# A change to a kernel

A Trainium2 kernel in raw Bass. Each change is traced through the code before it is run; then its result is given, and at the end why.

## The inputs

From the reference program:

~~~python
kernel_name = 'mk_adj_preln_d1_adj_r2_9347f2'
_drawn_inputs = setup_inputs
def setup_inputs(seed: int=0):
    np.random.seed(seed)
    _w = jnp.asarray
    def _rec_inputs():
        import jax
        import jax.numpy as jnp
        _gk = jax.random.key(seed)
        x = 7.22e-05 + 1 * jax.random.normal(jax.random.fold_in(_gk, 1), (32, 256, 512), jnp.float32)
        _a = jax.random.bernoulli(jax.random.fold_in(_gk, 2), 0.0078125, (32, 256, 256))
        _a = jnp.logical_or(_a, jnp.swapaxes(_a, -1, -2))
        _a = jnp.logical_or(_a, jnp.eye(256, dtype=bool))
        _af = _a.astype(jnp.float32)
        _af = _af * jax.random.uniform(jax.random.fold_in(_gk, 3), (32, 256, 256), jnp.float32, 0.05, 4.42607)
        adj = _af
        return (x, adj)
    x, adj = _rec_inputs()
    def _L0_gnn_setup():
        import jax, jax.numpy as jnp
        import numpy as np
        NUM_HEADS = 16
        key = jax.random.key(seed)
        ks = jax.random.split(key, 7)
        B, N, D = (16, 256, 512)
        return {'x': jax.random.normal(ks[0], (B, N, D), dtype=jnp.float32), 'spatial_encoding': jax.random.normal(ks[1], (B, N, N), dtype=jnp.float32), 'edge_encoding': jax.random.normal(ks[2], (B, N, N), dtype=jnp.float32), 'Wq': jax.random.normal(ks[3], (D, D), dtype=jnp.float32) * D ** (-0.5), 'Wk': jax.random.normal(ks[4], (D, D), dtype=jnp.float32) * D ** (-0.5), 'Wv': jax.random.normal(ks[5], (D, D), dtype=jnp.float32) * D ** (-0.5), 'Wo': jax.random.normal(ks[6], (D, D), dtype=jnp.float32) * D ** (-0.5)}
    _L0_gnn_all = _L0_gnn_setup()
    _L0_gnn_in = {k: v for k, v in _L0_gnn_all.items() if k in ('Wq', 'Wk', 'Wv', 'Wo')}
    del _L0_gnn_all
    return {'x': x, 'adj': adj, 'L0_gnn_Wq': _L0_gnn_in['Wq'], 'L0_gnn_Wk': _L0_gnn_in['Wk'], 'L0_gnn_Wv': _L0_gnn_in['Wv'], 'L0_gnn_Wo': _L0_gnn_in['Wo']}
def setup_inputs(seed=0):
    import zlib
    import numpy as np
    out = dict(_drawn_inputs(seed))
    spreads = {}
    factors = {'L0_gnn_Wq': 3.433, 'L0_gnn_Wk': 3.386}
    for name, (base, spread) in spreads.items():
        noise = np.random.default_rng([zlib.crc32(name.encode()), seed]).standard_normal(out[name].shape)
        drawn = base * np.exp(spread * noise) if base else spread * noise
        out[name] = jnp.asarray(drawn.astype(out[name].dtype))
    for name, factor in factors.items():
        out[name] = (out[name] * factor).astype(out[name].dtype)
    return out
~~~

## The kernel

This version passes the check below. Parts that the changes do not touch are left out, as marked.

~~~python
# ... lines 1 to 4 stand in the diff
F32 = mybir.dt.float32
F16 = mybir.dt.float16
I32 = mybir.dt.int32
ACT = mybir.ActivationFunctionType
ALU = mybir.AluOpType
AX = mybir.AxisListType
NB, N, D, H = 32, 256, 512, 16
HD = D // H
P = 128
NU = N // P
NC = D // P
HC = P // HD
NK = 3
# ... lines 18 to 20 left out
DOWN = 2.0 ** -19
UP = H_UP + W_UP - 19
K_UP = 16.0 * D ** -0.5
K_SUM_DOWN = 1.0 / N
# ... lines 25 to 31 stand in the diff
    def __init__(self, i, off, prev, cur, nxt):
        self.i, self.off = i, off
        self.prev, self.cur, self.nxt = prev, cur, nxt
        self.first = i == 0 and off == -1 if isinstance(i, int) else False
    def batch(self, d):
        return 2 * self.i + (self.off + d)
    def par(self, d):
        return (self.off + d) % 2
    def half(self, d):
        return self.i + (self.off + d) // 2
    def has(self, d):
        return {-1: self.prev, 0: self.cur, 1: self.nxt}[d]
    def uses(self, j):
        return self.prev if j in (4, 5) else self.nxt
def emit(nc, x_d, adj_d, wq_d, wk_d, wv_d, wo_d, out_d):
# ... lines 47 to 50 left out
    with ctx:
        def sb(name, shape, dt=F32):
            return ctx.enter_context(nc.sbuf_tensor(name, shape, dt))
        def sem(name):
            return ctx.enter_context(nc.semaphore(name))
        ident = sb("ident", [P, P])
        head_mask = sb("head_mask", [P, HC])
        w_nat = sb("w_nat", [P, 4, NC, D])
        w_hi = sb("w_hi", [P, 4, NC, D], F16)
        w_lo = sb("w_lo", [P, 4, NC, D], F16)
# ... lines 61 to 71 left out
        xs = sb("xs", [P, 2, NU, D])
        xn = sb("xn", [P, NU, D])
        x_res = sb("x_res", [P, 2, NU, D])
# ... lines 75 to 81 stand in the diff
        var_s = sb("var_s", [P, NU])
        rstd = sb("rstd", [P, NU])
        minus_half = sb("minus_half", [P, NU])
        ht_hi = sb("ht_hi", [P, 2, NC, N], F16)
        ht_lo = sb("ht_lo", [P, 2, NC, N], F16)
        q_hi = sb("q_hi", [P, NC, N], F16)
        q_lo = sb("q_lo", [P, NC, N], F16)
        k_hi = sb("k_hi", [P, NC, N], F16)
        k_lo = sb("k_lo", [P, NC, N], F16)
        k_sum = sb("k_sum", [P, NC])
        k_diag = sb("k_diag", [P, NC, HC], F16)
        q_stack = sb("q_stack", [NK * HD, 2, HC, NC, N], F16)
        k_stack = sb("k_stack", [NK * HD, 2, HC, NC, N], F16)
        v_sb = sb("v_sb", [P, 2, NU, D])
        logits = sb("logits", [P, 4, NU, N])
        probs = sb("probs", [P, 4, NU, N])
        row_min = sb("row_min", [P, 2, NU, H])
# ... lines 99 to 105 stand in the diff
        o_norm = sb("o_norm", [P, 2, N])
        probs_t = sb("probs_t", [P, 2, NY, NU, N])
        p16 = sb("p16", [P, NX, 2, NU * N], F16)
        pt16 = sb("pt16", [P, 2, NX, 4 * NU, P], F16)
        v16 = sb("v16", [P, 2, 2, NX, NU, NC, HD], F16)
# ... lines 111 to 117 stand in the diff
        waits_met = sem("waits_met")
        w_in = [sem(f"w_in{w}") for w in range(4)]
        x_in = [sem(f"x_in{i}") for i in range(2)]
# ... lines 121 to 124 left out
        k_stacked = [sem(f"k_stacked{j}") for j in range(HC)]
# ... lines 126 to 138 left out
        stat_step = sem("stat_step")
        ln_stats = sem("ln_stats")
# ... lines 141 to 148 left out
        pj_hi = sem("pj_hi")
        pj_taken = [sem(f"pj_taken{i}") for i in range(2)]
        k_diag_ready = sem("k_diag_ready")
        scores_ready = sem("scores_ready")
# ... lines 153 to 166 stand in the diff
        norm_taken = sem("norm_taken")
        o_ready = sem("o_ready")
        o_hi_ready = sem("o_hi_ready")
        o_split = sem("o_split")
        def need(eng, s, value):
            if isinstance(value, int) and value <= 0:
                return
            eng.wait_ge(s, value)
        def settle(eng):
            eng.sem_inc(waits_met, 1)
        def by_dma(h):
            return NX * (h // HC) + XJ.index(h % HC)
        def by_pe(h):
            return NY * (h // HC) + YJ.index(h % HC)
        def turned_before(t, d, h):
# ... lines 182 to 187 stand in the diff
            return (NJ // 2) * t.batch(1) + (j // 2 + 1)
        def full_step(t, j):
            if t.nxt:
                return 3 if j == 3 and not t.prev else 1
            return {4: 5, 5: 3}[j]
        def taken_step(t, j):
            if t.nxt:
                return 2 if j in (2, 3) and not t.prev else 1
            return 4
        def bank_free_at(t, j):
            return pj_taken_at(t, j) - (1 if t.nxt else 3)
        def aux_at(t, k):
            return 3 * t.batch(1) + (k + 3)
        def head(t, s):
# ... lines 202 to 212 stand in the diff
        def pair(i):
            a = Slot(i, 1, True, True, True)
            return a, Slot(i, 2, True, True, True)
        last = Slot(0, NB - 1, True, True, False)
        tail = Slot(0, NB, True, False, False)
        LOOPS = (NB - 2) // 2
        def run(eng, slot):
            slot(first)
            slot(second)
# ... lines 222 to 224 left out
            slot(last)
            slot(tail)
        block = ctx.enter_context(nc.Block())
        @block.sync
        def _(sp):
            def load_w(w, w_d):
                sp.dma_start(w_nat[:, w], w_d.rearrange("(o p) k -> p o k", p=P)).then_inc(w_in[w], 16)
            sp.dma_start(xs[:, 0], xv[0]).then_inc(x_in[0], 16)
# ... lines 233 to 235 left out
            sp.dma_start(xs[:, 1], xv[1]).then_inc(x_in[1], 16)
            sp.dma_start(adj_raw[:, 0], av[0]).then_inc(adj_in[0], 16)
            load_w(3, wo_d)
            for i in range(2):
                sp.sem_inc(out_done[i], 16 * NU)
            def stack(t, dst, blk, part, j, signal):
# ... lines 242 to 248 stand in the diff
                settle(sp)
                need(sp, pv_done, NC * t.batch(0) + (c - 1))
                settle(sp)
                sp.dma_start_transpose(pt16[:, c % 2, k], p16[:, k].rearrange("p l n -> p (l n)"))\
# ... lines 253 to 259 stand in the diff
                        need(sp, adj_scaled, t.batch(1))
                        need(sp, adj_checked, t.batch(1))
                        sp.dma_start(adj_raw[:, t.par(2)], av[wrap(t, 2)]).then_inc(adj_in[t.par(2)], 16)
                    if s == 0 and t.cur:
                        sp.wait_ge(out_done[t.par(0)], 16 * NU * t.half(0) + 16 * NU)
                        sp.dma_start(x_res[:, t.par(0)], xv[t.batch(0)]).then_inc(xres_in[t.par(0)], 16)
                    if s in (5, 6) and t.nxt:
                        if s == 5:
                            need(sp, scores_ready, H * t.batch(0))
                        sp.wait_ge(pj_hi, 4 * t.batch(1) + 2)
                        for j in range(HC):
                            stack(t, q_stack, s - 5, q_hi, j, q_stacked)
                    if s == 7 and t.nxt:
                        for g in range(2):
# ... lines 274 to 287 stand in the diff
            def wrap(t, d):
                b = t.batch(d)
                return b % NB
            run(sp, slot)
            for i in range(2):
                sp.wait_ge(out_done[i], 16 * NU * (NB // 2 + 1))
                sp.wait_ge(x_in[i], 16 * (NB // 2 + 1))
                sp.wait_ge(adj_in[i], 16 * (NB // 2 + (i == 0)))
        @block.gpsimd
        def _(pool):
# ... lines 298 to 305 left out
            def layernorm(t, d):
                pool.wait_ge(ln_stats, NU * (t.batch(d) + 1))
                g.tensor_tensor(rstd[:], var_s[:], minus_half[:], ALU.pow).then_inc(rstd_ready, 1)
                pool.wait_ge(rstd_ready, t.batch(d) + 1)
                if d == 2:
                    pool.wait_ge(aux_full, aux_at(t, 1) - 3 if not t.first else 2)
                settle(pool)
                for u in range(NU):
                    g.tensor_scalar(xn[:, u, :], xs[:, t.par(d), u, :], neg_mean[:, u:u + 1],
                                    rstd[:, u:u + 1], ALU.add, ALU.mult).then_inc(xn_ready, 1)
            layernorm(first, 1)
            def scale_adj(t):
                pool.wait_ge(adj_in[t.par(1)], 16 * t.half(1) + 16)
                need(pool, logits_ready, NU * H * t.batch(0))
                settle(pool)
                g.tensor_scalar(adj_s[:, t.par(1)], adj_raw[:, t.par(1)], adj_scale[:, 0:1], 1.0,
                                ALU.mult, ALU.mult).then_inc(adj_scaled, 1)
            def split_probs(t, s):
                d, h = head(t, s)
                if d is None or h % HC not in XJ:
                    return
                k = XJ.index(h % HC)
                pool.wait_ge(p_hi, NC * NX * t.batch(d) + by_dma(h) + 1)
                settle(pool)
                g.tensor_tensor(p16[:, k, 1], probs[:, h % 4].rearrange("p u n -> p (u n)"), p16[:, k, 0],
                                ALU.subtract).then_inc(p_split, 1)
            def take_o(t, d, c):
                pool.wait_ge(o_hi_ready, NC * t.batch(d) + (c + 1))
                settle(pool)
                g.tensor_tensor(o_lo[:, t.par(d), c, :], o_norm[:, c % 2], o_hi[:, t.par(d), c, :],
                                ALU.subtract).then_inc(o_split, 1)
            def split_v(t):
                for u in range(NU):
                    pool.wait_ge(pj_taken[u], (NJ // 2) * (t.batch(0) + 1))
                need(pool, pv_done, NC * (t.batch(0) - 1) + 1)
                settle(pool)
                for k, j in enumerate(XJ):
                    v_of = v_sb[:, t.par(0)].rearrange("p u (c j d) -> p u c j d", c=NC, j=HC)[:, :, :, j, :]
                    n = 2 * NX * t.batch(0) + 2 * k
                    g.tensor_scalar(v16[:, t.par(0), 0, k], v_of, 1.0, 1.0, ALU.mult, ALU.mult).then_inc(v16_ready, 1)
                    pool.wait_ge(v16_ready, n + 1)
                    settle(pool)
                    g.tensor_tensor(v16[:, t.par(0), 1, k], v_of, v16[:, t.par(0), 0, k], ALU.subtract)\
                     .then_inc(v16_ready, 1)
            def slot(t):
                if t.first:
                    pool.wait_ge(scales_ready, 2)
# ... lines 353 to 368 stand in the diff
                         .then_inc(k_diag_ready, 1)
            run(pool, slot)
        @block.scalar
        def _(act):
# ... lines 373 to 377 left out
            def take_weight(w, kc, bank):
                act.wait_ge(wt_ready, NC * w + kc + 1)
                a.activation(w_hi[:, w, kc, :], ps[:, bank, :], ACT.Copy, scale=w_scale[:, w:w + 1])\
                 .then_inc(wt_hi_taken, 1)
            def take_h(t, d, k, full):
                act.wait_ge(aux_full, full)
                a.activation(ht_hi[:, t.par(d), 2 * k:2 * k + 2, :],
                             ps[:, AUX_BANK, :].rearrange("p (c n) -> p c n", c=2), ACT.Relu)\
                 .then_inc(aux_hi, 1)
            take_h(first, 1, 0, 1)
            take_weights(0)
            take_h(first, 1, 1, 2)
            take_weights(1)
            def exp_rows(t, s):
                d, h = head(t, s)
# ... lines 393 to 402 stand in the diff
                d, h = head(t, s)
                if d is None or h % HC not in XJ:
                    return
                c, k = h // HC, XJ.index(h % HC)
                act.wait_ge(probs_ready, H * t.batch(d) + (h + 1))
                need(act, pt16_in[(c + 1) % 2][k], 16 * (2 * t.batch(d) + (c + 1) // 2))
                a.activation(p16[:, k, 0], probs[:, h % 4].rearrange("p u n -> p (u n)"), ACT.Copy)\
                 .then_inc(p_hi, 1)
            def take_probs_t(t, s):
                d, h = head(t, s)
                if d is None or h % HC not in YJ:
                    return
# ... lines 415 to 422 stand in the diff
                a.activation(norm_t[:], ps[:, PV_BANK, N:2 * N], ACT.Copy).then_inc(norm_taken, 1)
            def take_o(t, d, c):
                act.wait_ge(o_ready, NC * t.batch(d) + (c + 1))
                if c == 0:
                    act.wait_ge(pj_full, NJ * t.batch(d) + 6)
                a.activation(o_hi[:, t.par(d), c, :], o_norm[:, c % 2], ACT.Copy).then_inc(o_hi_ready, 1)
            def take_q(t, g):
                act.wait_ge(pj_full, pj_full_at(t, g))
                if g == 0:
                    need(act, q_stacked, 16 * NK * HC * t.batch(1))
                    if not t.first:
                        act.wait_ge(aux_full, aux_at(t, 2) - 3)
                a.activation(q_hi[:, 2 * g:2 * g + 2, :],
                             ps[:, PJ_BANK + g, :].rearrange("p (c n) -> p c n", c=2), ACT.Copy,
                             scale=-DOWN).then_inc(pj_hi, 1)
            def take_k(t, g):
                act.wait_ge(pj_full, pj_full_at(t, 2 + g))
                if g == 0:
                    need(act, scores_ready, H * t.batch(0) + HC if t.cur else 0)
                for c in range(2):
                    e = a.activation(k_hi[:, 2 * g + c, :], ps[:, PJ_BANK + g, N * c:N * c + N], ACT.Copy,
                                     scale=DOWN, accum_out=k_sum[:, 2 * g + c:2 * g + c + 1])
                e.then_inc(pj_hi, 1)
            def take_v(t, d, u):
                act.wait_ge(pj_full, NJ * t.batch(d) + (7 + u))
                if u == 0:
                    need(act, pv_done, NC * t.batch(d - 1))
                a.activation(v_sb[:, t.par(d), u, :], ps[:, PJ_BANK + u, :], ACT.Copy, scale=DOWN)\
# ... lines 451 to 475 stand in the diff
                    if t.first and s == 8:
                        take_weights(2)
                    if t is second and s - 1 in range(WO_STEP, WO_STEP + NC):
# ... lines 479 to 484 stand in the diff
            v = nc.vector
            v.memset(w_up[:], 2.0 ** W_UP).then_inc(consts_dve, 1)
            v.memset(head_mask[:], 0.0).then_inc(consts_dve, 1)
            dve.wait_ge(consts_dve, 2)
            v.memset(w_up[:, 1:2], K_UP * 2.0 ** W_UP).then_inc(consts_dve, 1)
# ... lines 490 to 508 stand in the diff
                dve.wait_ge(w_in[w], 16)
                v.tensor_reduce(out=w_max[:, w:w + 1], in_=w_nat[:, w].rearrange("p o k -> p (o k)"),
                                axis=AX.X, op=ALU.max, apply_absolute_value=True).then_inc(w_max_found, 1)
            def weight_row_max(w):
                dve.wait_ge(w_row_turned, w + 1)
                v.reduce_max(w_row_max[0:1, w:w + 1], ps[0:1, max_bank(w), 0:P], AX.X).then_inc(w_row_max_found, 1)
            def weight_scale(w):
                one, step = slice(w, w + 1), 3 * w
                dve.wait_ge(w_top_found, w + 1)
                v.tensor_scalar(w_top[:, one], ps[:, max_bank(w), TOP_COL + w:TOP_COL + w + 1],
                                2.0 ** (-20 if w < 2 else -60), None, ALU.max).then_inc(scale_step, 1)
                dve.wait_ge(scale_step, step + 1)
                v.tensor_scalar(w_pow[:, one].bitcast(I32), w_top[:, one].bitcast(I32), 0x7F800000, None,
                                ALU.bitwise_and).then_inc(scale_step, 1)
                dve.wait_ge(scale_step, step + 2)
                v.reciprocal(w_inv[:, one], w_pow[:, one]).then_inc(scale_step, 1)
                dve.wait_ge(scale_step, step + 3)
                if w == 1:
                    v.tensor_scalar(sigma[:], w_pow[:, 0:1], w_pow[:, 1:2], 2.0 ** -(2 * UP + 4),
                                    ALU.mult, ALU.mult)
                    v.tensor_scalar(adj_scale[:], w_inv[:, 0:1], w_inv[:, 1:2], -2.0 * 2.0 ** (2 * UP + 4),
                                    ALU.mult, ALU.mult)
                if w == 3:
                    v.tensor_scalar(out_scale[:], w_pow[:, 2:3], w_pow[:, 3:4], 2.0 ** -(UP + W_UP),
                                    ALU.mult, ALU.mult)
                v.tensor_tensor(w_scale[:, one], w_inv[:, one], w_up[:, one], ALU.mult)\
# ... lines 535 to 539 left out
            def weight_chunk_rest(w, kc, bank):
                dve.wait_ge(wt_hi_taken, NC * w + kc + 1)
                v.scalar_tensor_tensor(out=w_lo[:, w, kc, :], in0=ps[:, bank, :],
                                       scalar=w_scale[:, w:w + 1], in1=w_hi[:, w, kc, :],
                                       op0=ALU.mult, op1=ALU.subtract).then_inc(wt_taken, 1)
            def take_h(t, d, k, n_hi):
                dve.wait_ge(aux_hi, n_hi)
                two = ps[:, AUX_BANK, :].rearrange("p (c n) -> p c n", c=2)
# ... lines 548 to 554 stand in the diff
            weight_max(0)
            weight_row_max(0)
            weight_scale(0)
            take_h(first, 1, 0, 1)
# ... lines 559 to 561 left out
            take_h(first, 1, 1, 2)
            weight_scale(1)
            weight_rest(1)
            def logit_rows(t, s):
                d, h = head(t, s)
                if d is None:
                    return
                dve.wait_ge(scores_ready, H * t.batch(d) + (h + 1))
                if h == 0:
                    dve.wait_ge(adj_scaled, t.batch(d) + 1)
# ... lines 572 to 589 stand in the diff
                dve.wait_ge(probs_ready, H * t.batch(d) + HC * (c + 1))
                need(dve, norm_turned, NC * t.batch(d) + (c - 1))
                settle(dve)
                hs, n = slice(HC * c, HC * c + HC), NC * t.batch(d) + c
                v.reciprocal(recip[:], row_sum[:, t.par(d), :, hs]).then_inc(norm_step, 1)
                v.scalar_tensor_tensor(out=some[:], in0=row_min[:, t.par(d), :, hs], scalar=0.0,
# ... lines 596 to 598 left out
                settle(dve)
                wide = [P, NU, HC, HD]
                v.tensor_tensor(norm[:, c % 2].rearrange("p u (j d) -> p u j d", j=HC),
                                recip[:].unsqueeze(3).broadcast_to(wide), some[:].unsqueeze(3).broadcast_to(wide),
                                ALU.mult).then_inc(norm_ready, 1)
            def take_o(t, d, c):
                dve.wait_ge(norm_taken, NC * t.batch(d) + (c + 1))
                dve.wait_ge(pv_done, NC * t.batch(d) + (c + 1))
                need(dve, o_split, NC * t.batch(d) + (c - 1))
                settle(dve)
                v.tensor_tensor(o_norm[:, c % 2], ps[:, PV_BANK, 0:N], norm_t[:], ALU.mult).then_inc(o_ready, 1)
            def take_qk(t, j):
                dve.wait_ge(pj_hi, 4 * t.batch(1) + (j + 1))
                g = j % 2
                hi, lo = (q_hi, q_lo) if j < 2 else (k_hi, k_lo)
                v.scalar_tensor_tensor(out=lo[:, 2 * g:2 * g + 2, :].rearrange("p c n -> p (c n)"),
                                       in0=ps[:, PJ_BANK + g, :], scalar=-DOWN if j < 2 else DOWN,
                                       in1=hi[:, 2 * g:2 * g + 2, :].rearrange("p c n -> p (c n)"),
                                       op0=ALU.mult, op1=ALU.subtract).then_inc(pj_taken[g], taken_step(t, j))
            def check_adj(t):
                dve.wait_ge(adj_in[t.par(1)], 16 * t.half(1) + 16)
                v.tensor_reduce(out=adj_max[:, t.par(1), :], in_=adj_raw[:, t.par(1)], axis=AX.X, op=ALU.max,
                                apply_absolute_value=True).then_inc(adj_checked, 1)
            def test_rows(t):
                dve.wait_ge(aux_full, aux_at(t, 2))
                dve.wait_ge(adj_checked, t.batch(1) + 1)
                v.scalar_tensor_tensor(out=some_qk[:, t.par(1)],
                                       in0=ps[:, AUX_BANK, 0:NU * H].rearrange("p (u h) -> p u h", u=NU),
                                       scalar=0.0,
                                       in1=adj_max[:, t.par(1), :].unsqueeze(2).broadcast_to([P, NU, H]),
# ... lines 629 to 633 left out
            def residual(t, u):
                dve.wait_ge(pj_full, pj_full_at(t, 4 + u))
                dve.wait_ge(xres_in[t.par(-1)], 16 * t.half(-1) + 16)
                v.scalar_tensor_tensor(out=x_res[:, t.par(-1), u, :], in0=ps[:, PJ_BANK + u, :],
                                       scalar=out_scale[:, 0:1], in1=x_res[:, t.par(-1), u, :],
# ... lines 639 to 668 stand in the diff
                    if t.first:
                        if s == 3:
# ... lines 671 to 677 left out
                    if t is second:
# ... lines 679 to 689 left out
        def _(pe):
            mm, tr = nc.tensor.matmul, nc.tensor.transpose
# ... lines 692 to 708 left out
            def turn_max(w):
                pe.wait_ge(w_max_found, w + 1)
                need(pe, scale_step, 3 * w)
                if w == 3:
                    pe.wait_ge(aux_taken, aux_at(first, 2))
                tr(ps[0:1, max_bank(w), 0:P], w_max[:, w:w + 1], ident[:]).then_inc(w_row_turned, 1)
# ... lines 715 to 719 left out
            def turn_last_weights(kc):
                if kc < 2:
                    pe.wait_ge(pj_taken[kc], bank_free_at(second, 4 + kc))
# ... lines 723 to 762 left out
            def project_last(t, d, c):
                pe.wait_ge(o_split, NC * t.batch(d) + (c + 1))
                for u in range(NU):
                    if c == 0:
                        pe.wait_ge(pj_taken[u], bank_free_at(tail, 4 + u))
                    for k, (a, b) in enumerate(THREE):
                        m = mm(ps[:, PJ_BANK + u, :], O[a][:, t.par(d), c, P * u:P * u + P], W[b][:, 3, c, :],
                               start=(c == 0 and k == 0), stop=(c == NC - 1 and k == len(THREE) - 1))
                    if c == NC - 1:
                        m.then_inc(pj_full, full_step(tail, 4 + u))
            def project(t, s):
                j, part = s // 2, s % 2
                if not t.uses(j) or t is tail:
                    return
                if part == 0:
                    need(pe, pj_taken[j % 2], bank_free_at(t, j))
                    if j == 0:
                        pe.wait_ge(aux_taken, 2 if t.first else aux_at(t, 1) - 3)
                    if j == 4:
                        pe.wait_ge(o_split, NC * t.batch(0))
                    if t.first and j in (0, 2, 6):
                        pe.wait_ge(wt_taken, NC * (1 + {0: 0, 2: 1, 6: 2}[j]))
                    if t is second and j in (6, 7):
                        pe.wait_ge(wt_taken, NC * 3 + NC - 7 + j)
                products = part_products(t, j)
                half = len(products) // 2
                for o, l, r, start, stop in products[half * part:half * part + half]:
                    m = mm(o, l, r, start=start, stop=stop)
                if part == 1:
                    m.then_inc(pj_full, full_step(t, j))
            def scores(t, s):
                d, h = head(t, s)
                if d is None:
                    return
                c, j = h // HC, h % HC
                if h == 0:
# ... lines 799 to 807 stand in the diff
                d, h = head(t, s)
                if d is None or h % HC not in YJ:
# ... lines 810 to 819 stand in the diff
                pe.wait_ge(norm_ready, NC * t.batch(d) + (c + 1))
                need(pe, o_ready, NC * t.batch(d) + c)
                if t is second and c == 0:
                    pe.wait_ge(scale_step, 3 * 2 + 1)
                for u in range(NU):
                    m = tr(ps[:, PV_BANK, N + P * u:N + P * u + P],
                           norm[:, c % 2, u, :], ident[:])
                m.then_inc(norm_turned, 1)
# ... lines 828 to 835 stand in the diff
                        pe.wait_ge(pj_taken[u], (NJ // 2) * (t.batch(d) + 1))
                    pe.wait_ge(v16_ready, 2 * NX * (t.batch(d) + 1))
                for mh in range(NU):
                    for j in range(HC):
                        o = ps[HD * j:HD * j + HD, PV_BANK, 0:N]
                        if j in YJ:
                            h = HC * c + j
                            m = mm(o, v_sb[:, t.par(d), mh, HD * h:HD * h + HD],
                                   probs_t[:, c % 2, YJ.index(j), mh, :], start=(mh == 0), stop=(mh == NU - 1))
                            continue
                        k = XJ.index(j)
                        for i, (a, b) in enumerate(THREE):
                            m = mm(o, v16[:, t.par(d), a, k, mh, c, :],
                                   pt16[:, c % 2, k, 2 * NU * b + mh:2 * NU * b + mh + NU + 1:NU, :],
                                   start=(mh == 0 and i == 0), stop=(mh == NU - 1 and i == len(THREE) - 1))
                m.then_inc(pv_done, 1)
            def row_test(t):
                pe.wait_ge(k_diag_ready, t.batch(1) + 1)
                pe.wait_ge(aux_taken, aux_at(t, 2) - 1)
                for u in range(NU):
                    for c in range(NC):
                        m = mm(ps[:, AUX_BANK, H * u + HC * c:H * u + HC * c + HC],
                               q_hi[:, c, P * u:P * u + P], k_diag[:, c, :], start=True, stop=True)
                m.then_inc(aux_full, 1)
            def slot(t):
                for s in range(H):
                    if t.first:
# ... lines 863 to 867 left out
                    if t is second:
# ... lines 869 to 872 left out
                        if s == 7:
                            pe.wait_ge(scale_step, 3 * 3 + 1)
# ... lines 875 to 886 stand in the diff
                        project(t, s + 4)
                    turn_probs(t, s)
                    if t.nxt:
# ... lines 890 to 900 stand in the diff
                    if t.cur and s >= 4 and s % 4 == 2:
# ... lines 902 to 911 stand in the diff
    import numpy as _np
    import concourse.bacc as _bacc
    from concourse import mybir as _mybir
    from concourse.bass_utils import run_bass_kernel_spmd as _run
# ... lines 916 to 924 left out
~~~

## The check

Each version is built for the chip and then run in the instruction-level simulator with its race detector on. The run must end, and the outputs must be finite and agree with the reference within bounds. A version can fail by a data race, a semaphore race, a deadlock, NaN or inf, wrong values, a read of memory that it has not written, or a refusal by the build. The simulator fills memory that was never written with NaN and refuses most reads of bytes that still belong to an earlier tile.

## Change 1, to the kernel above

~~~diff
--- before.py
+++ after.py
@@ -1,4 +1,3 @@
-import math
 import concourse.bass as bass
 from concourse import mybir
 from contextlib import ExitStack
@@ -25,7 +24,7 @@
 XJ = (0, 2)
 YJ = tuple(j for j in range(HC) if j not in XJ)
 NX, NY = len(XJ), len(YJ)
-EXP_UP = 14.0 * math.log(2.0)
+S_OF = (0, 1, 2) * 5 + (1,)
 JOBS = ("q01", "q23", "k01", "k23", "o0", "o1", "v0", "v1")
 NJ = len(JOBS)
 class Slot:
@@ -75,7 +74,6 @@
         adj_raw = sb("adj_raw", [P, 2, NU, N])
         adj_s = sb("adj_s", [P, 2, NU, N])
         adj_max = sb("adj_max", [P, 2, NU])
-        x_sum = sb("x_sum", [P, NU])
         stats = sb("stats", [P, NU, 6])
         mean_var = sb("mean_var", [P, NU, 2])
         neg_mean = sb("neg_mean", [P, NU])
@@ -99,7 +97,6 @@
         row_sum = sb("row_sum", [P, 2, NU, H])
         some_qk = sb("some_qk", [P, 2, NU, H])
         some = sb("some", [P, NU, HC])
-        exp_bias = sb("exp_bias", [P, 4, NU])
         recip = sb("recip", [P, NU, HC])
         norm = sb("norm", [P, 2, NU, P])
         norm_t = sb("norm_t", [P, N])
@@ -111,7 +108,7 @@
         o_hi = sb("o_hi", [P, 2, NC, N], F16)
         o_lo = sb("o_lo", [P, 2, NC, N], F16)
         ps = ctx.enter_context(nc.psum_tensor("ps", [P, 8, 512], F32))
-        S_BANK, PT_BANK, PV_BANK, PJ_BANK, AUX_BANK = 0, 2, 4, 5, 7
+        S_BANK, PT_BANK, PV_BANK, PJ_BANK, AUX_BANK = 0, 3, 4, 5, 7
         W_BANKS, TOP_COL = 4, P
         def max_bank(w):
             return PV_BANK if w < 3 else AUX_BANK
@@ -153,14 +150,13 @@
         logits_ready = sem("logits_ready")
         probs_ready = sem("probs_ready")
         pt_full = sem("pt_full")
-        pt_taken = [sem(f"pt_taken{i}") for i in range(2)]
+        pt_taken = sem("pt_taken")
         pv_done = sem("pv_done")
         p_hi = sem("p_hi")
         p_split = sem("p_split")
         pt16_in = [[sem(f"pt16_in{i}{k}") for k in range(NX)] for i in range(2)]
         v16_ready = sem("v16_ready")
         rows_tested = sem("rows_tested")
-        bias_ready = sem("bias_ready")
         norm_step = sem("norm_step")
         norm_ready = sem("norm_ready")
         norm_turned = sem("norm_turned")
@@ -182,6 +178,9 @@
             if h % HC in XJ:
                 return p_split, NC * NX * t.batch(d) + by_dma(h) - NX + 1
             return pt_full, NC * NY * t.batch(d) + by_pe(h) - NY + 1
+        def bank_user_before(h):
+            heads = [g for g in range(h - H, h) if S_OF[g % H] == S_OF[h]]
+            return heads[-1]
         def pj_full_at(t, j):
             return NJ * t.batch(1) + (j + 1)
         def pj_taken_at(t, j):
@@ -202,11 +201,13 @@
             d = s // H
             return (d, s % H) if t.has(d) else (None, None)
         def turn_h_steps(t):
-            return (9, 12) if t.first else (7, 10)
+            return (9, 12) if t.first else (7, 10) if t is second else (6, 9)
+        def round_h_steps(t):
+            return (9, 12) if t.first else (8, 11) if t is second else (7, 10)
         def take_h_steps(t):
-            return (9, 12) if t.first else (8, 11)
+            return (9, 12) if t.first or t is second else (8, 12)
         def residual_steps(t):
-            return (6, 8) if t is last else (10, 12)
+            return (6, 8) if t is last else (11, 13)
         WO_STEP = 7
         first = Slot(0, -1, False, False, True)
         second = Slot(0, 0, False, True, True)
@@ -242,7 +243,7 @@
                 sp.dma_start(dst[HD * blk:HD * blk + HD, t.par(1), j],
                              part[HD * j:HD * j + HD]).then_inc(signal, 16)
             def turn(t, h):
-                if not t.cur or h % HC not in XJ:
+                if not t.cur or h < 0 or h % HC not in XJ:
                     return
                 c, k = h // HC, XJ.index(h % HC)
                 sp.wait_ge(p_split, NC * NX * t.batch(0) + by_dma(h) + 1)
@@ -253,7 +254,7 @@
                   .then_inc(pt16_in[c % 2][k], 16)
             def slot(t):
                 for s in range(H):
-                    turn(t, s)
+                    turn(t, s - 1)
                     if s == 0 and t.nxt:
                         sp.wait_ge(xn_ready, NU * t.batch(2))
                         sp.dma_start(xs[:, t.par(3)], xv[wrap(t, 3)]).then_inc(x_in[t.par(3)], 16)
@@ -274,14 +275,18 @@
                             sp.wait_ge(pj_taken[g], pj_taken_at(t, g))
                         for j in range(HC):
                             stack(t, q_stack, 2, q_lo, j, q_stacked)
-                    if s in (9, 10, 11, 12) and t.nxt:
-                        if s == 9:
-                            for g in range(2):
-                                sp.wait_ge(pj_taken[g], pj_taken_at(t, 2 + g))
-                        for blk, part in enumerate((k_hi, k_lo, k_hi)):
-                            stack(t, k_stack, blk, part, s - 9, k_stacked[s - 9])
-                    if s in (13, 14) and t.prev:
-                        u = s - 13
+                    if s in (9, 11) and t.nxt:
+                        sp.wait_ge(pj_hi, 4 * t.batch(1) + 4)
+                        for j in (s - 9, s - 8):
+                            for blk in (0, 2):
+                                stack(t, k_stack, blk, k_hi, j, k_stacked[j])
+                    if s in (10, 12) and t.nxt:
+                        for g in range(2):
+                            sp.wait_ge(pj_taken[g], pj_taken_at(t, 2 + g))
+                        for j in (s - 10, s - 9):
+                            stack(t, k_stack, 1, k_lo, j, k_stacked[j])
+                    if s in (14, 15) and t.prev:
+                        u = s - 14
                         sp.wait_ge(pj_taken[u], pj_taken_at(t, 4 + u))
                         sp.dma_start(ov[t.batch(-1)][:, u, :], x_res[:, t.par(-1), u, :])\
                           .then_inc(out_done[t.par(-1)], 16)
@@ -353,16 +358,16 @@
                 for s in range(H):
                     if s == 0 and t.nxt:
                         scale_adj(t)
-                    if s == 2 and t.cur:
+                    split_probs(t, s)
+                    if s == 1 and t.cur:
                         split_v(t)
-                    if s in (0, 4) and t.prev:
+                    if s == 2 and t.nxt:
+                        layernorm(t, 2)
+                    if s in (2, 6) and t.prev:
                         take_o(t, -1, NC - 2 + s // 4)
-                    if s % 4 == 0 and s >= 8 and t.cur:
+                    if s in (10, 14) and t.cur:
                         take_o(t, 0, s // 4 - 2)
-                    split_probs(t, s + 1)
-                    if s == 4 and t.nxt:
-                        layernorm(t, 2)
-                    if s == 9 and t.nxt:
+                    if s == 10 and t.nxt:
                         pool.wait_ge(pj_hi, 4 * t.batch(1) + 4)
                         g.tensor_tensor(k_diag[:], k_sum[:].unsqueeze(2).broadcast_to([P, NC, HC]),
                                         head_mask[:].unsqueeze(1).broadcast_to([P, NC, HC]), ALU.mult)\
@@ -393,10 +398,10 @@
                 if d is None:
                     return
                 need(act, *turned_before(t, d, h))
-                act.wait_ge(bias_ready, H * t.batch(d) + (h + 1))
                 for u in range(NU):
+                    act.wait_ge(logits_ready, NU * H * t.batch(d) + (NU * h + u + 1))
                     e = a.activation(probs[:, h % 4, u, :], logits[:, h % 4, u, :], ACT.Exp,
-                                     bias=exp_bias[:, h % 4, u:u + 1], scale=-1.0,
+                                     bias=row_min[:, t.par(d), u, h:h + 1], scale=-1.0,
                                      accum_out=row_sum[:, t.par(d), u, h:h + 1])
                 e.then_inc(probs_ready, 1)
             def round_probs(t, s):
@@ -415,8 +420,8 @@
                 c, k, n = h // HC, YJ.index(h % HC), by_pe(h)
                 act.wait_ge(pt_full, NC * NY * t.batch(d) + n + 1)
                 need(act, pv_done, NC * t.batch(d) + (c - 1))
-                a.activation(probs_t[:, c % 2, k], ps[:, PT_BANK + n % 2, :].rearrange("p (m n) -> p m n", m=NU),
-                             ACT.Copy).then_inc(pt_taken[n % 2], 1)
+                a.activation(probs_t[:, c % 2, k], ps[:, PT_BANK, :].rearrange("p (m n) -> p m n", m=NU),
+                             ACT.Copy).then_inc(pt_taken, 1)
             def take_norm(t, d, c):
                 act.wait_ge(norm_turned, NC * t.batch(d) + (c + 1))
                 need(act, o_ready, NC * t.batch(d) + c)
@@ -451,25 +456,24 @@
                  .then_inc(pj_taken[u], 1)
             def slot(t):
                 for s in range(H):
-                    if s == 2 and t.prev:
+                    if s == 1 and t.prev:
                         take_norm(t, -1, NC - 1)
-                    if s % 4 == 2 and s >= 4 and t.cur:
+                    if s % 4 == 1 and s >= 5 and t.cur:
                         take_norm(t, 0, s // 4 - 1)
-                    if s in (0, 4) and t.prev:
-                        take_o(t, -1, NC - 2 + s // 4)
-                    if s % 4 == 0 and s >= 8 and t.cur:
-                        take_o(t, 0, s // 4 - 2)
-                    take_probs_t(t, s - 1)
-                    round_probs(t, s + 1)
-                    if s == 0 and t.cur:
-                        take_v(t, 0, 1)
                     if t.nxt:
                         if s in (2, 4):
                             take_q(t, s // 2 - 1)
                         if s in (6, 8):
                             take_k(t, s // 2 - 3)
-                        if s in take_h_steps(t):
-                            k = take_h_steps(t).index(s)
+                    if s in (1, 5) and t.prev:
+                        take_o(t, -1, NC - 2 + s // 4)
+                    if s in (9, 13) and t.cur:
+                        take_o(t, 0, s // 4 - 2)
+                    if s == 0 and t.cur:
+                        take_v(t, 0, 1)
+                    if t.nxt:
+                        if s in round_h_steps(t):
+                            k = round_h_steps(t).index(s)
                             take_h(t, 2, k, aux_at(t, k))
                         if s == 14:
                             take_v(t, 1, 0)
@@ -479,6 +483,8 @@
                         kc = s - 1 - WO_STEP
                         take_weight(3, kc, PJ_BANK + kc % 2)
                     exp_rows(t, s + 2)
+                    round_probs(t, s + 1)
+                    take_probs_t(t, s - 1)
             run(act, slot)
         @block.vector
         def _(dve):
@@ -490,19 +496,18 @@
             for j in range(HC):
                 v.memset(head_mask[HD * j:HD * j + HD, j:j + 1], K_SUM_DOWN).then_inc(consts_dve, 1)
             dve.wait_ge(consts_dve, 3 + HC)
-            def ln_sum(t, d):
-                dve.wait_ge(x_in[t.par(d)], 16 * t.half(d) + 16)
-                v.reduce_sum(x_sum[:], xs[:, t.par(d)], AX.X).then_inc(stat_step, 1)
             def ln_statistics(t, d, u):
+                if u == 0:
+                    dve.wait_ge(x_in[t.par(d)], 16 * t.half(d) + 16)
                 v.bn_stats(stats[:, u, :], xs[:, t.par(d), u, :]).then_inc(stat_step, 1)
             def ln_mean_var(t, d):
-                step = (1 + 2 * NU) * t.batch(d)
+                step = 2 * NU * t.batch(d)
                 for u in range(NU):
-                    dve.wait_ge(stat_step, step + (u + 2))
+                    dve.wait_ge(stat_step, step + (u + 1))
                     settle(dve)
                     v.bn_aggr(mean_var[:, u, :], stats[:, u, :]).then_inc(stat_step, 1)
-                dve.wait_ge(stat_step, step + (1 + 2 * NU))
-                v.tensor_scalar(neg_mean[:], x_sum[:], -1.0 / D, None, ALU.mult).then_inc(ln_stats, 1)
+                dve.wait_ge(stat_step, step + 2 * NU)
+                v.tensor_scalar(neg_mean[:], mean_var[:, :, 0], -1.0, None, ALU.mult).then_inc(ln_stats, 1)
                 v.tensor_scalar(var_s[:], mean_var[:, :, 1], EPS, 2.0 ** (-2 * H_UP), ALU.add, ALU.mult)\
                  .then_inc(ln_stats, 1)
             def weight_max(w):
@@ -548,7 +553,6 @@
                 v.scalar_tensor_tensor(out=ht_lo[:, t.par(d), 2 * k:2 * k + 2, :], in0=two, scalar=0.0,
                                        in1=ht_hi[:, t.par(d), 2 * k:2 * k + 2, :],
                                        op0=ALU.max, op1=ALU.subtract).then_inc(aux_taken, 1)
-            ln_sum(first, 1)
             for u in range(NU):
                 ln_statistics(first, 1, u)
             ln_mean_var(first, 1)
@@ -572,18 +576,10 @@
                 need(dve, probs_ready, H * t.batch(d) + (h - 3))
                 settle(dve)
                 for u in range(NU):
-                    v.tensor_tensor_reduce(out=logits[:, h % 4, u, :], in0=ps[:, S_BANK + h % 2, N * u:N * u + N],
+                    v.tensor_tensor_reduce(out=logits[:, h % 4, u, :], in0=ps[:, S_BANK + S_OF[h], N * u:N * u + N],
                                            in1=adj_s[:, t.par(d), u, :], scale=sigma[:, 0:1], scalar=3e38,
                                            op0=ALU.add, op1=ALU.min,
                                            accum_out=row_min[:, t.par(d), u, h:h + 1]).then_inc(logits_ready, 1)
-            def bias_rows(t, s):
-                d, h = head(t, s)
-                if d is None:
-                    return
-                dve.wait_ge(logits_ready, NU * (H * t.batch(d) + (h + 1)))
-                settle(dve)
-                v.tensor_scalar(exp_bias[:, h % 4, :], row_min[:, t.par(d), :, h], EXP_UP, None, ALU.add)\
-                 .then_inc(bias_ready, 1)
             def invert(t, d, c):
                 if c == 0:
                     dve.wait_ge(rows_tested, 2 * (t.batch(d) + 1))
@@ -639,30 +635,27 @@
                                        op0=ALU.mult, op1=ALU.add).then_inc(pj_taken[u], taken_step(t, 4 + u))
             def slot(t):
                 for s in range(H):
-                    logit_rows(t, s + 2)
-                    if s % 4 == 3 and t.cur:
+                    logit_rows(t, s + 3)
+                    if s % 4 == 2 and t.cur:
                         invert(t, 0, s // 4)
                     if s == 3 and t.prev:
                         take_o(t, -1, NC - 1)
                     if s % 4 == 3 and s >= 4 and t.cur:
                         take_o(t, 0, s // 4 - 1)
-                    bias_rows(t, s + 2)
                     if t.nxt:
                         if s == (5 if t.first else 0):
-                            ln_sum(t, 2)
+                            ln_statistics(t, 2, 0)
                         if s == (5 if t.first else 1):
-                            ln_statistics(t, 2, 0)
-                        if s == (5 if t.first else 3):
                             ln_statistics(t, 2, 1)
                             ln_mean_var(t, 2)
-                        if s in (2, 4, 6, 8):
-                            take_qk(t, s // 2 - 1)
-                        if s == (9 if t.first else 5):
+                        if s in (3, 5, 7, 9):
+                            take_qk(t, (s - 3) // 2)
+                        if s == (10 if t.first else 4):
                             check_adj(t)
                         if s in take_h_steps(t):
                             k = take_h_steps(t).index(s)
                             take_h(t, 2, k, 2 * t.batch(2) + (k + 1))
-                        if s == 13:
+                        if s == 14:
                             test_rows(t)
                     if t.prev and s in residual_steps(t):
                         residual(t, residual_steps(t).index(s))
@@ -799,9 +792,9 @@
                     pe.wait_ge(q_stacked, 16 * NK * HC * (t.batch(d) + 1))
                 if h < HC:
                     pe.wait_ge(k_stacked[j], 16 * NK * (t.batch(d) + 1))
-                need(pe, logits_ready, NU * (H * t.batch(d) + (h - 1)))
+                need(pe, logits_ready, NU * (H * t.batch(d) + bank_user_before(h) + 1))
                 for u in range(NU):
-                    m = mm(ps[:, S_BANK + h % 2, N * u:N * u + N], q_stack[:, t.par(d), j, c, P * u:P * u + P],
+                    m = mm(ps[:, S_BANK + S_OF[h], N * u:N * u + N], q_stack[:, t.par(d), j, c, P * u:P * u + P],
                            k_stack[:, t.par(d), j, c, :], start=True, stop=True)
                 m.then_inc(scores_ready, 1)
             def turn_probs(t, s):
@@ -810,10 +803,10 @@
                     return
                 pe.wait_ge(probs_ready, H * t.batch(d) + (h + 1))
                 n = by_pe(h)
-                need(pe, pt_taken[n % 2], (NC * NY // 2) * t.batch(d) + n // 2)
+                need(pe, pt_taken, NC * NY * t.batch(d) + n)
                 for mh in range(NU):
                     for u in range(NU):
-                        m = tr(ps[:, PT_BANK + n % 2, N * mh + P * u:N * mh + P * u + P],
+                        m = tr(ps[:, PT_BANK, N * mh + P * u:N * mh + P * u + P],
                                probs[:, h % 4, u, P * mh:P * mh + P], ident[:])
                 m.then_inc(pt_full, 1)
             def turn_norm(t, d, c):
@@ -828,8 +821,7 @@
             def values(t, d, c):
                 for k in range(NX):
                     pe.wait_ge(pt16_in[c % 2][k], 16 * (2 * t.batch(d) + (c // 2 + 1)))
-                for i in range(2):
-                    need(pe, pt_taken[i], (NC * NY // 2) * t.batch(d) + (NY * (c + 1) + 1 - i) // 2)
+                pe.wait_ge(pt_taken, NC * NY * t.batch(d) + NY * (c + 1))
                 pe.wait_ge(norm_taken, NC * t.batch(d) + (c + 1))
                 if c == 0:
                     for u in range(NU):
@@ -875,12 +867,13 @@
                     if t.first and s == H - 2:
                         pe.wait_ge(wt_taken, 3 * NC)
                     if not t.first:
-                        scores(t, s + 3)
+                        scores(t, s + 4)
                     elif s == H - 2:
                         scores(t, H)
                         scores(t, H + 1)
                     elif s == H - 1:
                         scores(t, H + 2)
+                        scores(t, H + 3)
                     if t is not last:
                         project(t, s)
                     elif s in (4, 5, 6, 7):
@@ -890,11 +883,11 @@
                         if s in turn_h_steps(t):
                             k = turn_h_steps(t).index(s)
                             turn_h(t, 2, k, aux_at(t, k))
-                        if s == (13 if t.first else 12):
+                        if s == 13:
                             row_test(t)
-                    if s == 1 and t.prev:
+                    if s == 0 and t.prev:
                         turn_norm(t, -1, NC - 1)
-                    if t.cur and s >= 4 and s % 4 == 1:
+                    if t.cur and s >= 4 and s % 4 == 0:
                         turn_norm(t, 0, s // 4 - 1)
                     if s == 2 and t.prev:
                         values(t, -1, NC - 1)
@@ -902,10 +895,10 @@
                         values(t, 0, s // 4 - 1)
                     if t is second and s in range(WO_STEP, WO_STEP + NC):
                         turn_last_weights(s - WO_STEP)
-                    if t is last and s in (9, 13):
-                        project_last(t, 0, s // 13)
-                    if t is tail and s in (1, 2):
-                        project_last(t, -1, NC - 3 + s)
+                    if t is last and s in (11, 15):
+                        project_last(t, 0, s // 15)
+                    if t is tail and s in (3, 4):
+                        project_last(t, -1, NC - 5 + s)
             run(pe, slot)
 _INS = ["x", "adj", "L0_gnn_Wq", "L0_gnn_Wk", "L0_gnn_Wv", "L0_gnn_Wo"]
 def kernel(**inputs):
~~~

### Trace

**Step 1. Inventory, in diff order.**
- `import math` and `EXP_UP` go; `S_OF` maps heads to three score banks.
- `x_sum` and `exp_bias` go.
- `PT_BANK` moves from banks 2-3 to bank 3 only; scores take banks 0-2.
- `pt_taken` becomes one semaphore; `bias_ready` goes.
- `bank_user_before` is new. The `turn_h`, `round_h`, `take_h` and residual steps are restated.
- SP: `turn(t, s - 1)`; the k stack is split over steps 9 to 12; output stores move to 14 and 15.
- Pool: `split_probs(t, s)`, `split_v` at 1, `layernorm` at 2, `take_o` at 2, 6, 10, 14, `k_diag` at 10.
- ACT: exp bias is `row_min`; `take_norm` at s%4==1, `take_o` at 1, 5, 9, 13; rounding and `take_probs_t` follow exp.
- DVE: statistics without the sum; `logit_rows(t, s + 3)`; `bias_rows` goes; `invert` at s%4==2; `take_qk` at 3, 5, 7, 9; `test_rows` at 14.
- PE: `scores(t, s + 4)`, one PT bank, `turn_norm` at s%4==0, `project_last` later.

**Step 2. Score banks.** `S_OF` gives heads 0..15 banks 0,1,2,...,0,1,2,1. Does every reuse wait for the right reader? Head 3 finds user 0 and waits for count 1 head. Head 15 finds 13 and waits for 14 heads. Head 0 finds -4, which is head 12 of the batch before; head 1 finds -1, head 15; head 2 finds -2, head 14. `need(pe, logits_ready, NU * (H * t.batch(d) + bank_user_before(h) + 1))` covers each exactly. DVE reaches head h-3 long before PE needs it: PE step s wants head s+1, taken at DVE step s-2. No race and no cycle.

**Step 3. PT bank.** Turn n waits for `NC * NY * t.batch(d) + n` increments, so every earlier copy out has finished. `values` waits for `NY * (c + 1)` copies, which are all copies of group c. Only ACT increments `pt_taken`, in order, so no second increment can satisfy these waits.

**Step 4. Exp bias.** Who writes `row_min` before ACT reads it? `tensor_tensor_reduce` writes it as `accum_out` and increments `logits_ready`; ACT waits for `NU * h + u + 1` for each u. The pointer is `[P, 1]` fp32, as ACT takes. Dropping 2^14 leaves probabilities at most 1. The fp16 halves keep an absolute error near 2^-25 against a row sum of at least 1, and `recip` uses the same sum. Values stay good.

**Step 5. Layer norm.** Each batch now gives 2·NU = 4 `stat_step` increments, and `step = 2 * NU * t.batch(d)` matches. Aggregation u waits for step+u+1: for u=0 the first stats have finished, for u=1 both have. The negated mean waits for step+4. `neg_mean` is overwritten one slot later, after DVE's `take_h` waited on `aux_hi`, which descends from the Pool normalisation through PE. That holds.

**Step 6. k stack.** Each j receives blocks 0 and 2 after `pj_hi` 4b+4 (b here is batch(1)), then block 1 after `pj_taken`. The total is 48 per batch, and PE waits for `16 * NK`. j=0,1 complete at SP step 10 and j=2,3 at SP step 12; PE wants them at 12 to 15. DVE's last `take_qk` is at step 9, before SP 10 needs it. It closes.

**Step 7. First slot.** DVE step 13 now waits for head 0's scores, which PE issues at step 14. PE's `row_test` at 13 needs DVE's step 12 `take_h`, already done. PE also waits for `wt_taken` 12 at step 14; the DVE lines placing weight 2 are left out, but PE's step 12 projection already asks for the same count. Nothing printed forms a cycle.

**Step 8. Middle slot, output chain.** Group c: PE `turn_norm` at 4c+4, ACT `take_norm` at 4c+5, PE `values` at 4c+6, DVE `take_o` at 4c+7, ACT `take_o` at 4c+9, Pool `take_o` at 4c+10. For c=3 of the previous batch these are PE 0, ACT 1, PE 2, DVE 3, ACT 5, Pool 6. `project` j=4 runs at PE step 8 and waits on `o_split` for this group. Pool step 6 needs nothing from PE step 8, so middle slots run.

**Step 9. Slot `last`.** Here `elif s in (4, 5, 6, 7):` calls `project(t, s + 4)`, so j=4 part 0 runs at PE step 4, not 8. Is its `o_split` wait still reachable? `last` has batch(0) = 31, so `pe.wait_ge(o_split, NC * t.batch(0))` asks for 124. Batches 0 to 30 supply exactly 124, so group 3 of batch 30 is required.

That increment is Pool's `take_o(t, -1, 3)` at step 6, which waits for `o_hi_ready` 4·30+4 = 124. ACT supplies it in `take_o(t, -1, 3)` at step 5.

In ACT's step 5, what stands in front? `if s % 4 == 1 and s >= 5 and t.cur:` calls `take_norm(t, 0, 0)` first, and it waits for `norm_turned` ≥ 4·31+1 = 125.

PE makes the 125th `norm_turned` in `turn_norm(t, 0, 0)`, under `if t.cur and s >= 4 and s % 4 == 0`, at step 4. In that step the order is `scores`, then `project(t, s + 4)`, then `turn_probs`, then `turn_norm`. The blocked wait precedes it on the same in-order sequencer.

The cycle is: PE waits for `o_split` 124, Pool for `o_hi_ready` 124, ACT for `norm_turned` 125, and PE would issue that only after its wait.

**Step 10. Can anything break the cycle?** Could another increment reach 124 early? Pool's `take_o(t, 0, 0)` comes at step 10, behind step 6. Could `norm_turned` be at 125 already? Batches 0 to 30 give 124, the last at PE step 0 of this slot. In the version before, ACT's `take_o(t, -1, 3)` stood at step 4 and `take_norm(t, 0, 0)` at step 6, so PE step 4 could be served. The new order puts the norm copy ahead. The cycle holds on every schedule.

**Step 11. Remaining places.** `turn_h` at PE 6 and 9, rounding at ACT 7 and 10, DVE at 8 and 12, and the row test at PE 13 agree in order. In `second`, 7/10, 8/11 and 9/12 agree too. SP's `turn` of head s-1 skips only head 15, which is not in `XJ`. `project_last` at 11 and 15 follows Pool 10 and 14.

**Step 12. Forecast.** The printed waits show no race and no wrong number before the last slot. In the last slot PE, ACT and Pool wait on one another whatever the timing, so the expected failure is a hang.

Verdict before the run: it deadlocks (chance of passing: 4 in 100).

### Result

The version deadlocked.

~~~text
DeadlockException: Deadlock detected!
simulate(): machine quiescent with 17 timeline(s) still parked — deadlock:
  Core 0: PL waits for ACT, ACT waits for PE, PE waits for PL.
  The program has branches, so an instruction said to be still to come may never run.
  Core 0: PL is stuck at I-884 (EventSemaphore, just before kernel.py:335): p_hi (Sem151) is 251 and must be >= 252. ACT I-1858 (Activation, kernel.py:414) would add 1, but comes 7 instructions after I-1847, where ACT is stuck; 4 more instructions would add to it.
  Core 0: ACT is stuck at I-1847 (EventSemaphore, just before kernel.py:428): norm_turned (Sem161) is 124 and must be >= 125. PE I-4682 (Matmult, kernel.py:818) would add 1, but comes 8 instructions after I-4673, where PE is stuck; 3 more instructions would add to it.
  Core 0: PE is stuck at I-4673 (Matmult, kernel.py:783): o_split (Sem165) is 123 and must be >= 124.
~~~

## Trying a fix

Step 9 found this cycle: PE needs `o_split` 124 and ACT `norm_turned` 125. Pool stops earlier in step 6, at `split_probs` for head 6: `p_hi` 252 needs ACT's blocked step 5. PE's early project must follow its step 4 `turn_norm`; reordering ACT alone leaves Pool waiting.

~~~diff
--- before.py
+++ after.py
@@ -877,6 +877,6 @@
                     if t is not last:
                         project(t, s)
-                    elif s in (4, 5, 6, 7):
-                        project(t, s + 4)
+                    elif s in (6, 7, 8, 9):
+                        project(t, s + 2)
                     turn_probs(t, s)
                     if t.nxt:
~~~

PE step 4 now reaches `turn_norm`, so ACT 5 and Pool 6 can finish before PE 6 needs `o_split` 124. The same four job halves run. DVE's residuals at 6 and 8 wait for PE 7 and 9, which need DVE scores and outputs only up to step 7. `project_last` at 11 still follows both residuals. The tail and races past the old stop remain the risk, since the deadlock could have hidden them. Chance of passing: 86 in 100.

The patched version passed the check.

The run confirms that the last slot now ends and that no race or wrong value lay behind the hang; the patched version was not run on a chip. The patch cures the fault and gives up two steps of the early start. The cause's "must follow its step 4 `turn_norm`" is too strong, and so is "reordering ACT alone leaves Pool waiting", which holds where `take_o` alone is moved, but not in general: putting ACT's `take_o` and head 6's `round_probs` ahead of `take_norm` would free Pool as well.

## Why change 1 failed

The rule comes from the code's waits and in-order instruction streams: an increment cannot come from behind a wait that depends on it. Before the change, ACT's `take_o` stood at step 4, its `take_norm` at step 6 and Pool's `take_o` at step 4, so the early job in slot `last` could be served. A chip would hang too: the waits are unsatisfiable on every schedule.

The trace in hindsight. The forecast was right. Step 9 decided it from the printed schedules.

Step 9 is false in "Pool for `o_hi_ready` 124": Pool is parked one call earlier, in `split_probs` of head 6. ACT blocks that too, so the cycle is the same.

Step 2 is false in "PE step s wants head s+1, taken at DVE step s-2" for four heads. Head 15 (PE step 11) waits for head 13, from DVE step 10; the next batch's head 1 (PE step 13) waits for head 15, from DVE step 12. Both are s-1. The next batch's heads 0 and 2 (PE steps 12 and 14) wait for heads 12 and 14, from DVE steps 9 and 11, which are s-3. None of the four is what stopped the run.

Step 7 leaned on left-out lines for the weight waits. The pass of the patched version, which leaves the first and middle slots as they were, supports both steps 7 and 8.

To carry over. When steps are moved in a software pipeline over in-order engines, walk each special slot (first, second, last, tail) separately. Check that no wait stands ahead, on its own engine, of an instruction the awaited increment depends on.
